# A change to a kernel

A Trainium2 kernel in raw Bass. Each change is traced through the code before it is run; then its result is given, and at the end why.

## The inputs

From the reference program:

~~~python
kernel_name = 'mk_prb_d2_jaxref_r8_d3ea71'
~~~

The reference program's inputs, by name, type and shape:

~~~text
L0_attn_x: float32 [8, 512, 128]
L0_attn_Wqkv: float32 [384, 128]
L0_attn_bqkv: float32 [384]
L0_attn_Wout: float32 [128, 128]
L0_attn_bout: float32 [128]
L0_attn_gamma: float32 [128]
L0_attn_beta: float32 [128]
L0_ffn_gate_w: float32 [8, 128]
L0_ffn_gate_up_w: float32 [8, 1024, 128]
L0_ffn_down_w: float32 [8, 128, 512]
L1_attn_Wz: float32 [2, 128, 128]
L1_attn_bz: float32 [2, 128]
L1_attn_Wh: float32 [2, 128, 128]
L1_attn_bh: float32 [2, 128]
L1_ffn_Wp: float32 [128, 128]
L1_ffn_sim_matrix: float32 [8, 128]
L1_ffn_temperature: float32 []
L1_ffn_W1: float32 [8, 128, 512]
L1_ffn_b1: float32 [8, 512]
L1_ffn_W2: float32 [8, 512, 128]
L1_ffn_b2: float32 [8, 128]
~~~

## The kernel

This version passes the check below. Parts that the changes do not touch are left out, as marked.

~~~python
import concourse.bass as bass
from concourse import mybir
from concourse.alu_op_type import AluOpType as ALU
from contextlib import ExitStack
P = 128
B, S, D = 8, 512, 128
NT = B * S // P
TPS = S // P
HT, HG = NT // 2, B // 2
H, HE = 16, 8
HV = HE + 1
QW = 2 * D + H * HV
E, F = 8, 512
FC = F // P
NBLK = 2 * NT + E - 1
NB = 2 * HT + E - 1
NS = 4
N0 = 2 * NB
ROW = D
FEAT_EPS = 1e-4
LN_EPS = 1e-5
NORM_EPS = 1e-12
LOADS = 4
TPL = NT // LOADS
NXG, NXT, NYB, NHT = 8, 3, 4, 3
NWS, W_AHEAD, T_AHEAD = 6, 4, 7
NEX = 8
LAG = 14
NX = NB + 12
BIG = 3.0e38
PIECE = 8
CHUNKS = 2 * HT // PIECE
DUMMY = 2 * NT * P
ROOT_SEED = float(0x5f3759df)
BEHIND = (1, 1, 2, 2)
RESULTS_AT = (None, 2, 3, 3)
RESULTS_ADD_AT = (5, 6, 8, 9)
STORE_AT = (13, 14, 15, 16)
# ... lines 39 to 56 stand in the diff
G_BANK, U_BANK, X_BANK, Y_BANK = 0, 1, 2, 3
M_BANK, T_BANK, S_BANK = 3, 4, 7
class Chain:
    def __init__(self, engine, sem):
        self.engine, self.sem, self.n = engine, sem, 0
    def add(self, ins):
        ins.then_inc(self.sem, 1)
        self.n += 1
    def wait(self):
        self.engine.wait_ge(self.sem, self.n)
    def link(self, ins):
        self.add(ins)
        self.wait()
def after(engine, sem, n):
    if n > 0:
        engine.wait_ge(sem, n)
def uses(n, slots, slot):
    return len(range(slot, n, slots))
def build(nc, x_d, wqkv_d, bqkv_d, wout_d, bout_d, gamma_d, beta_d, gatew_d, gu_d, dw_d,
          wz_d, bz_d, wh_d, bh_d, wp_d, sim_d, temp_d, w1_d, b1_d, w2_d, b2_d, list0_d, list1_d, res_d, out_d):
    fp32, bf16 = mybir.dt.float32, mybir.dt.bfloat16
    i32, u32 = mybir.dt.int32, mybir.dt.uint32
    ACT = mybir.ActivationFunctionType
    AX = mybir.AxisListType
    ctx = ExitStack()
    with ctx:
# ... lines 83 to 88 left out
        x = sb("x", [P, NT * D])
        xn = sb("xn", [P, NT * ROW])
        xnT = sb("xnT", [P, NT * P])
# ... lines 92 to 94 left out
        big = sb("big", [P, NT * QW])
# ... lines 96 to 129 left out
        sim = sb("sim", [E, D])
        simn = sb("simn", [E, 4])
        simT = sb("simT", [P, E])
        st = sb("st", [P, NT * 6])
        sto = st
        ln = sb("ln", [P, 8 * NT])
        lg = sb("lg", [P, HT * E])
        rs = [sb(f"rs{k}", [P, HT]) for k in range(8)]
        r9 = sb("r9", [P, E + 1])
        r8 = [sb(f"r8_{k}", [P, E]) for k in range(5)]
        r8i = [sb(f"r8i_{k}", [P, E], i32) for k in range(2)]
# ... lines 141 to 143 left out
        dsti = [sb(f"dsti{k}", [P, 2 * HT], i32) for k in range(2)]
        base, low, away = (sb(f"dst_{k}", [P, 2 * HT]) for k in ("base", "low", "away"))
        rows = [sb(f"rows{k}", [P, NB], i32) for k in range(2)]
        tokens = [sb(f"tokens{k}", [P, NB], i32) for k in range(2)]
        slot_wgt = [sb(f"slot_wgt{k}", [P, NB]) for k in range(2)]
        bexf = sb("bexf", [1, NB])
        bex = [sb(f"bex{s}", [1, NB], i32) for s in range(NS)]
# ... lines 151 to 162 left out
        rank = scr[:, 7680:7936]
# ... lines 164 to 180 left out
        def result(r, p):
            return yr[r % HG][p] if r < HG * (NS - 1) else y_tail[r % HG][p]
# ... lines 183 to 189 left out
        xs_in = sems("xs_in", NS)
# ... lines 191 to 193 left out
        var_ready, sqrt_ready, rstd_ready = sem("var_ready"), sem("sqrt_ready"), sem("rstd_ready")
        o_rstd = sem("o_rstd")
# ... lines 196 to 229 left out
        SMALL = [(wqkv, wqkv_d), (wout, wout_d), (gatew, gatew_d), (wz, wz_d), (wh, wh_d), (wps[:, 0:D], wp_d),
                 (bzh[:, 0:2], bz_d), (bzh[:, 2:4], bh_d), (sim, sim_d),
# ... lines 232 to 236 left out
        res_rows = res_d[0:2 * NT * P, :].rearrange("(t p) d -> p t d", p=P)
# ... lines 238 to 269 left out
        def xn_wait(engine, l, g):
            if l == 0:
                engine.wait_ge(xn_pool, 2 * (g + 1))
                engine.wait_ge(xn_act, 2 * (g + 1))
            else:
                engine.wait_ge(xn_dve, (TPS - 1) * (g + 1))
                engine.wait_ge(xn_act, HT + g + 1)
# ... lines 277 to 286 left out
        def gru_slot(k):
            a, i = divmod(k, B)
            return GRU_FROM[a] + 2 * i
        def gru_units(slot, behind):
            return [k for k in range(2 * B) if gru_slot(k) + behind == slot]
        def gru_outs(slot, behind):
            return [g for g in range(B) if GRU_FROM[g // HG] + GRU_OUT_AFTER[g % HG] + behind == slot]
        @block.sync
        def _(sp):
            for k in range(LOADS):
                sp.dma_start(group(x, k, TPL), x_rows[:, k * TPL:(k + 1) * TPL, :]).then_inc(x_in[k], 16)
            def store_tokens(l, g):
                xn_wait(sp, l, g)
# ... lines 300 to 319 left out
            def stage_stored(s):
                for slot in range(NYB):
                    sp.wait_ge(y_out[slot], 16 * uses((s + 1) * NB, NYB, slot))
            def load_results(s, k):
# ... lines 324 to 327 left out
                if r == 0:
                    attention_read(NT - 8)
                if 1 <= s < NS - 1:
                    sp.wait_ge(list_psum, s + 2)
                if r < HG * (NS - 1):
                    after(sp, y_added, r - HG + 1)
                for p in range(2):
                    sp.dma_start(group(result(r, p), 0), res_rows[:, p * NT + g * TPS:p * NT + (g + 1) * TPS, :])\
                        .then_inc(y_in[k] if s < NS - 1 else y_last[k], 16)
# ... lines 337 to 349 left out
            for s in range(NS):
# ... lines 351 to 353 left out
                for b in range(NB):
                    if b + W_AHEAD < NB:
                        load_weights(s, b + W_AHEAD)
                    if s in (1, 2):
                        for k in range(HG):
                            if b == AT[s]["store"][k]:
# ... lines 360 to 363 left out
                    if s == 1 and 12 <= b < 12 + E:
                        e = b - 12
                        if e == 0:
                            attention_read(NT)
                            load_bias()
                        sp.dma_start(w2[:, e * F:(e + 1) * F], w2_d[:, e * F:(e + 1) * F]).then_inc(w2_in, 16)
                    if s == NS - 1 and b in STORE_AT:
                        store_out(STORE_AT.index(b))
            sp.wait_ge(gate_psum, NS * NB)
            for k in range(HG):
                load_results(NS - 1, k)
# ... lines 375 to 378 left out
        def _(pool):
# ... lines 380 to 382 left out
            c.wait()
            def select(t, pattern, base, mult, op, value):
                c.add(pool.affine_select(out=t, in_=t, compare_op=op, fill=value, base=base, pattern=pattern,
# ... lines 386 to 391 left out
            c.wait()
            select(blocks, [[HE, H], [0, HV]], HE - 1, -1, ALU.is_ge, 0.0)
            for to, pattern, first, mult in ((lane, [[1, P]], 0, 0), (block_at, [[P, NB]], 0, 0), (dummy_row, [[P, NB]], DUMMY, 1),
                                             (token_row, [[NT * P, 2], [P, HT]], -DUMMY, 1)):
                c.add(pool.iota(to[:], pattern, base=first, channel_multiplier=mult, allow_small_or_imprecise_dtypes=True))
            c.add(pool.iota(rev[:], [[-1, E]], base=E, channel_multiplier=0, allow_small_or_imprecise_dtypes=True))
            c.wait()
            pool.memset(r9[:, 0:1], 0.0).then_inc(consts_ready, 1)
            def normalise(k):
                pool.wait_ge(rstd_ready, k + 1)
                for t in range(k * TPL, (k + 1) * TPL, 2):
                    pool.tensor_scalar(xn[:, t * ROW:t * ROW + D], x[:, t * D:(t + 1) * D], ln[:, t:t + 1],
                                       ln[:, NT + t:NT + t + 1], ALU.subtract, ALU.mult).then_inc(xn_pool, 1)
            normalise(0)
            normalise(1)
            values = big[:].rearrange("p (t c) -> p t c", c=QW)[:, :, 2 * D:QW].rearrange("p t (h c) -> p t h c", c=HV)
            pool.memset(values[:, :, :, HE], 1.0).then_inc(ones_ready, 1)
            def fetch(n):
                s, b = divmod(n, NB)
                if b == 0:
                    pool.wait_ge(list_read, s + 1)
                    pool.wait_ge(xs_in[s], 16 * HG)
                after(pool, xgT_psum, n - NXG + 1)
                pool.indirect_dma_start(xg[n % NXG], None, stores[s % 2],
                                        bass.IndirectOffsetOnAxis(ap=tokens[s % 2][:, b:b + 1].bitcast(u32), axis=0))\
                    .then_inc(xg_in[n % NXG], 16)
            def put_result(n):
                pool.wait_ge(y_ready, n + 1)
                pool.indirect_dma_start(res_d, bass.IndirectOffsetOnAxis(ap=rows[n // NB % 2][:, n % NB:n % NB + 1].bitcast(u32), axis=0),
                                        yb[n % NYB], None).then_inc(y_out[n % NYB], 16)
            normalise(2)
            normalise(3)
            for n in range(T_AHEAD):
                fetch(n)
            for s in range(NS):
# ... lines 427 to 434 stand in the diff
                    if s == 1 and b == 9:
                        pool.wait_ge(prod_ready, NT)
                        pool.wait_ge(state_psum, B * (TPS - 1))
                        pool.wait_ge(qT_psum, B)
                        pool.memset(b2r, 0.0).then_inc(b2r_zero, 1)
                    if b >= 1:
                        put_result(n - 1)
        @block.tensor
        def _(pe):
            mm, xpose = nc.tensor.matmul, nc.tensor.transpose
            pe.wait_ge(consts_ready, 1)
            pe.wait_ge(small_in, NSMALL)
            def cols(j, n=P):
                return slice(j * n, (j + 1) * n)
            def to_channels(l, g):
                n = l * B + g
                xn_wait(pe, l, g)
                after(pe, xT_ready, n - 1)
                at = 4 * l + g % 2
                for j in range(TPS):
                    t = g * TPS + j
# ... lines 456 to 482 left out
            def ranks(s):
# ... lines 484 to 547 left out
            def attention_step(b):
# ... lines 549 to 551 left out
                if b == 0:
                    bias_wait(pe, NT // 2 - 1)
# ... lines 554 to 561 left out
                if b < NT:
                    running(b)
                    update(b)
            def routers():
                pe.wait_ge(simn_ready, 1)
                pe.wait_ge(prod_ready, NT)
                xpose(bank[4][:, 0:E], sim[:], ident[0:E, 0:E])
# ... lines 569 to 581 left out
            def boundary(s, b):
# ... lines 583 to 587 left out
                for k in range(HG):
                    if at["xT"][k] == b:
# ... lines 590 to 595 left out
                for k in range(HG):
                    if at["proj"][k] == b:
                        to_router(g0 + k)
                route_side(s, b)
            def route_side(s, b):
                if AT[s]["ranks"] == b:
                    ranks(s + 1)
                for k in range(CHUNKS):
                    if AT[s]["chunks"][k] == b:
# ... lines 605 to 645 left out
            def ffn(s):
# ... lines 647 to 651 left out
                for b in range(NB + behind):
# ... lines 653 to 661 left out
                    if s < 2 and b < NB:
                        attention_step(n - LAG)
                    if s == 0:
                        if b + QKV_FROM < NT // 2:
# ... lines 666 to 700 left out
            def recurrence(slot):
                for k in gru_units(slot, 0):
                    gru(k)
                for a in range(2):
                    if slot == GRU_FROM[a] + 8:
                        xpose_comb(a)
                for g in gru_outs(slot, 0):
# ... lines 708 to 711 left out
            ranks(0)
# ... lines 713 to 725 left out
        def _(act):
# ... lines 727 to 731 left out
            def root(l, k):
                act.wait_ge(var_ready, l * LOADS + k + 1)
                ts = slice(k * TPL, (k + 1) * TPL)
                fn(ln[:, 4 * NT:5 * NT][:, ts], ln[:, 3 * NT:4 * NT][:, ts], ACT.Sqrt).then_inc(sqrt_ready, 1)
            def normalise(l, t):
                act.wait_ge(rstd_ready, LOADS + t // HT + 1 if l else t // TPL + 1)
                fn(xn[:, t * ROW:t * ROW + D], x[:, t * D:(t + 1) * D], ACT.Identity, bias=ln[:, 2 * NT + t:2 * NT + t + 1],
                   scale=ln[:, NT + t:NT + t + 1]).then_inc(xn_act, 1)
# ... lines 740 to 758 left out
            def gap(s):
                act.wait_ge(gap_ready, s + 1)
                fn(rs[5][:], rs[4][:], ACT.Tanh, scale=0.5).then_inc(gap_tanh, 1)
            root(0, 0)
            for k in range(2):
                for t in range(k * TPL + 1, (k + 1) * TPL, 2):
                    normalise(0, t)
                if k == 0:
                    root(0, 1)
            evict_xT(0, 0)
            evict_xT(0, 1)
            root(0, 2)
            root(0, 3)
# ... lines 772 to 774 left out
            for t in range(HT + 1, NT, 2):
# ... lines 776 to 778 left out
            gap(0)
# ... lines 780 to 799 left out
            def o_norm(t):
                act.wait_ge(o_rstd, t // HT + 1)
                o = attn_o[:, t * D:(t + 1) * D]
                fn(o, o, ACT.Identity, bias=ln[:, 2 * NT + t:2 * NT + t + 1], scale=ln[:, NT + t:NT + t + 1])\
# ... lines 804 to 839 left out
            def boundary_evictions(s, b):
                at, a = AT[s], s - 1
                for k in range(HG):
                    if b == at["xT_evict"][k]:
                        evict_xT(1, a * HG + k)
                for k in range(HG):
                    if b == at["proj_evict"][k]:
                        evict_router(a * HG + k)
            def boundary(s, b):
                at, a = AT[s], s - 1
                for k in range(HG):
                    if b == at["theirs"][k]:
                        normalise(1, a * HT + k * TPS + TPS - 1)
                if b == at["gap"]:
                    gap(s + 1)
# ... lines 855 to 872 left out
            def ffn(s):
# ... lines 874 to 877 left out
                for b in range(NB + behind):
                    n = first + b
                    if s < 2 and b < NB:
                        attention_step(n - LAG - 1)
# ... lines 882 to 893 left out
                    if b < NB:
# ... lines 895 to 898 left out
                        for a in range(2):
                            if n == GRU_FROM[a] + 9:
                                evict_combT(a)
                    if s == 0:
                        for u in EXP_AT.get(b, ()):
                            exponentials(u)
                        if b == AT[0]["gap"]:
                            gap(1)
                    for t in range(NT):
                        a = t // HT
                        if s < 2 and b < NB and n == O_NORM_AT[a] + t % HT // O_NORM_TILES[a]:
                            o_norm(t)
                    if s in (1, 2):
                        boundary(s, b)
            for s in range(NS):
                ffn(s)
        @block.vector
        def _(dve):
            v = nc.vector
            c = Chain(dve, dve_step)
            def variances(stats, k0, k1):
                st6 = stats[:, k0 * 6:k1 * 6].rearrange("p (t k) -> p t k", k=6)
# ... lines 921 to 931 stand in the diff
                c.link(v.tensor_tensor(out=t, in0=t, in1=value, op=ALU.mult))
                c.link(v.tensor_scalar(t, t, -0.5, 1.5, ALU.mult, ALU.add))
# ... lines 934 to 968 stand in the diff
                    ts = range(k * TPL, (k + 1) * TPL, 2)
                else:
                    dve.wait_ge(rstd_ready, LOADS + k // HG + 1)
                    ts = range(k * TPS, (k + 1) * TPS - 1)
                for t in ts:
                    v.tensor_scalar(xn[:, t * ROW:t * ROW + D], x[:, t * D:(t + 1) * D], ln[:, t:t + 1],
                                    ln[:, NT + t:NT + t + 1], ALU.subtract, ALU.mult).then_inc(xn_dve, 1)
            def per_tile(a):
                return a[:].unsqueeze(2).to_broadcast([P, HT, E])
            def picks(s):
                eq_, cand, oh1, L2, oh2, scan, dest = rt
                revb = rev[:].unsqueeze(1).to_broadcast([P, HT, E])
                for scores, best, oh, r in ((lg[:], rs[0], oh1, rs[1]), (L2, rs[2], oh2, rs[3])):
                    yield v.tensor_reduce(out=best[:], in_=three(scores), axis=AX.X, op=ALU.max)
                    yield v.tensor_tensor(out=three(eq_), in0=three(scores), in1=per_tile(best), op=ALU.is_equal)
                    yield v.tensor_tensor(out=three(cand), in0=three(eq_), in1=revb, op=ALU.mult)
                    yield v.tensor_reduce(out=r[:], in_=three(cand), axis=AX.X, op=ALU.max)
                    yield v.tensor_tensor(out=three(oh), in0=three(cand), in1=per_tile(r), op=ALU.is_equal)
                    if oh is oh1:
                        yield v.scalar_tensor_tensor(out=L2, in0=oh1, scalar=-BIG, in1=lg[:], op0=ALU.mult, op1=ALU.add)
                v.tensor_tensor(out=m16[:].rearrange("p (e t) -> p t e", e=E), in0=three(oh1), in1=three(oh2),
                                op=ALU.add).then_inc(picks_ready, 1)
                v.tensor_tensor(out=rs[4][:], in0=rs[2][:], in1=rs[0][:], op=ALU.subtract).then_inc(gap_ready, 1)
            def places(s):
# ... lines 993 to 995 left out
                v.tensor_copy(rank, at[:, 0:2 * HT * E]).then_inc(ranks_read, 1)
                dve.wait_ge(ranks_read, s + 1)
                before, tot = rank[:, 0:HT * E], rank[:, HT * E:2 * HT * E]
                yield v.tensor_tensor_scan(out=scan, data0=ones[:], data1=tot, initial=0.0, op0=ALU.mult, op1=ALU.add)
                ends = scan.rearrange("p (e t) -> p e t", e=E)
                yield v.tensor_copy(r9[:, 1:E + 1], ends[:, :, HT - 1])
                yield v.tensor_tensor(out=r8[0][:], in0=r9[:, 1:E + 1], in1=r9[:, 0:E], op=ALU.subtract)
                yield v.tensor_scalar(r8i[0][:], r8[0][:], float(P - 1), None, ALU.add)
                sh = P.bit_length() - 1
                yield v.tensor_scalar(r8i[1][:], r8i[0][:], sh, sh, ALU.logical_shift_right, ALU.logical_shift_left)
                yield v.tensor_copy(r8[1][:], r8i[1][:])
                yield v.tensor_tensor_scan(out=r8[2][:], data0=ones[:, 0:E], data1=r8[1][:], initial=0.0,
                                           op0=ALU.mult, op1=ALU.add)
                yield v.tensor_tensor(out=r8[3][:], in0=r8[2][:], in1=r8[1][:], op=ALU.subtract)
                yield v.tensor_tensor(out=r8[4][:], in0=r8[3][:], in1=r9[:, 0:E], op=ALU.subtract)
                yield v.tensor_tensor(out=scan, in0=scan, in1=tot, op=ALU.subtract)
                yield v.tensor_tensor(out=scan, in0=scan, in1=before, op=ALU.add)
                yield v.tensor_tensor(out=dest.rearrange("p (e t) -> p e t", e=E), in0=ends,
# ... lines 1014 to 1016 left out
                c.add(v.tensor_scalar(w0, rs[5][:], -0.5, 0.5, ALU.mult, ALU.add))
                c.add(v.tensor_scalar(w1, rs[5][:], 0.5, 0.5, ALU.mult, ALU.add))
                for k, oh in enumerate((oh1, oh2)):
                    yield v.tensor_tensor(out=three(cand), in0=three(oh),
                                          in1=dest.rearrange("p (e t) -> p t e", e=E), op=ALU.mult)
                    yield v.tensor_reduce(out=dst[:, k * HT:(k + 1) * HT], in_=three(cand), axis=AX.X, op=ALU.add)
            def experts(s):
                eq_, cand, oh1, L2, oh2, scan, dest = rt
                w0, w1 = wgt[s % 2][:, 0:HT], wgt[s % 2][:, HT:2 * HT]
                yield v.tensor_tensor(out=three(cmpb), in0=block_at[0:1, :].unsqueeze(2).to_broadcast([1, NB, E]),
                                      in1=r8[2][0:1, :].unsqueeze(1).to_broadcast([1, NB, E]), op=ALU.is_ge)
                yield v.tensor_reduce(out=bexf[:], in_=three(cmpb), axis=AX.X, op=ALU.add)
                v.tensor_scalar(bex[s][:], bexf[:], float(E - 1), None, ALU.min).then_inc(blocks_ready, 1)
                if s >= 2:
                    after(dve, combT_psum, s - 2)
                    yield v.tensor_tensor(out=three(eq_), in0=three(oh1), in1=w0.unsqueeze(2).to_broadcast([P, HT, E]),
                                          op=ALU.mult)
                    yield v.tensor_tensor(out=three(cand), in0=three(oh2), in1=w1.unsqueeze(2).to_broadcast([P, HT, E]),
                                          op=ALU.mult)
                    c.wait()
                    v.tensor_tensor(out=comb, in0=eq_, in1=cand, op=ALU.add).then_inc(comb_ready, 1)
            def build_list(s):
# ... lines 1039 to 1044 left out
                if s >= 2:
                    dve.wait_ge(y_added, (s - 1) * HG)
                    dve.wait_ge(prod_ready, NT)
                yield v.tensor_copy(dsti[0][:], dst[:])
                yield v.tensor_scalar(dsti[1][:], dsti[0][:], sh, sh, ALU.logical_shift_right, ALU.logical_shift_left)
                yield v.tensor_copy(base[:], dsti[1][:])
                yield v.tensor_tensor(out=low[:], in0=dst[:], in1=base[:], op=ALU.subtract)
                yield v.scalar_tensor_tensor(out=away[:], in0=token_row[:], scalar=float(s % 2 * HT * P), in1=dst[:], op0=ALU.add,
                                             op1=ALU.subtract)
                for k in range(CHUNKS):
                    mine = slice(k * PIECE, (k + 1) * PIECE)
                    at, to = pick[:, mine, 0:NB], pick[:, mine, NB:2 * NB]
                    yield v.tensor_tensor(out=to, in0=block_at[:].unsqueeze(1).to_broadcast([P, PIECE, NB]),
                                          in1=per_token(base[:, mine], NB), op=ALU.is_equal)
                    yield v.tensor_tensor(out=at, in0=to, in1=per_token(away[:, mine], NB), op=ALU.mult)
                    yield v.tensor_tensor(out=to, in0=to, in1=per_token(wgt[s % 2][:, mine], NB), op=ALU.mult)
                    c.wait()
                    ins = v.tensor_tensor(out=hot[:, mine, :], in0=lane[:].unsqueeze(1).to_broadcast([P, PIECE, P]),
                                          in1=per_token(low[:, mine], P), op=ALU.is_equal)
                    ins.then_inc(list_built, 1)
                    yield True
            def read_list(s):
                dve.wait_ge(list_psum, s + 1)
                out = bank[(M_BANK, 7)[s // 2]]
                v.tensor_copy(slot_wgt[s % 2][:], out[:, NB:2 * NB])
                yield v.tensor_tensor(out=rows[s % 2][:], in0=out[:, 0:NB], in1=dummy_row[:], op=ALU.add)
                v.tensor_scalar(tokens[s % 2][:], rows[s % 2][:], HT * P - 1, None, ALU.bitwise_and).then_inc(list_read, 1)
            def advance(steps, n=99):
                for _ in range(n):
                    c.wait()
                    ins = next(steps, None)
                    if ins is None:
                        return
                    if ins is not True:
# ... lines 1079 to 1090 stand in the diff
            c.add(v.tensor_scalar(bzh2[:, 2:3], tempb[:], 0.0, 0.5, ALU.mult, ALU.add))
            c.add(v.tensor_scalar(wz[:, D:2 * D], wz[:, D:2 * D], -0.5, None, ALU.mult))
            c.add(v.tensor_scalar(wh[:, 0:D], wh[:, 0:D], 2.0, None, ALU.mult))
            c.add(v.tensor_scalar(wh[:, D:2 * D], wh[:, D:2 * D], -1.0, None, ALU.mult))
            c.add(v.reciprocal(rtemp[:], tempb[:]))
            v.tensor_scalar(bqkv_part, bqkvb, 1.0 / P, None, ALU.mult).then_inc(bias_spread, 1)
            def read_scores(a):
                dve.wait_ge(scored, (a + 1) * HG)
                v.tensor_copy(lg[:], bank[X_BANK][:, 0:HT * E]).then_inc(score_read, 1)
                dve.wait_ge(score_read, a + 1)
            def bias(u):
                dve.wait_ge(qkv_psum, u + 1)
                pair = QKV_BANKS[u % 2]
                src = ps[:, pair * 512:(pair + 2) * 512].rearrange("p (t c) -> p t c", t=2)
                v.tensor_tensor(out=pair_cols(u, 0, 2 * D), in0=src[:, :, 0:2 * D],
                                in1=bqkvb[:, 0:2 * D].unsqueeze(1).to_broadcast([P, 2, 2 * D]), op=ALU.add)
                for k in range(2):
                    ins = v.tensor_tensor(out=heads(value_cols(2 * u + k), HV)[:, :, 0:HE],
                                          in0=heads(src[:, k, 2 * D:3 * D]), in1=heads(bqkvb[:, 2 * D:3 * D]), op=ALU.add)
                ins.then_inc(qkv_biased, 1)
            def feature(u):
                qk = pair_cols(u, 0, 2 * D)
                dve.wait_ge(feat_exp, u + 1)
                v.tensor_scalar(qk, qk, FEAT_EPS, FEAT_EPS, ALU.add, ALU.max).then_inc(feat_max, 1)
                dve.wait_ge(feat_max, u + 1)
# ... lines 1116 to 1122 stand in the diff
            advance(build_list(0))
            advance(experts(0))
# ... lines 1125 to 1134 stand in the diff
                c.wait()
                v.tensor_tensor(out=pr.rearrange("p (h f e) -> p h f e", h=H, f=HV),
                                in0=tri_out.rearrange("p (h f e) -> p h f e", h=H, f=HV),
                                in1=heads(query_cols(t)).unsqueeze(2).to_broadcast([P, H, HV, HE]),
                                op=ALU.mult).then_inc(prod_ready, 1)
            def reduce(t):
                g, j = divmod(t, TPS)
                dve.wait_ge(prod_ready, t + 1)
                c.add(v.tensor_reduce(out=red[g % 2][:, j * H * HV:(j + 1) * H * HV], in_=heads(pr), axis=AX.X,
                                      op=ALU.add))
            def mask(t):
                g, j = divmod(t, TPS)
                if j == TPS - 1:
                    return
                dve.wait_ge(state_psum, g * (TPS - 1) + j + 1)
                after(dve, inter_psum, g)
                v.tensor_tensor(out=stt[j], in0=bank[S_BANK][:, 0:H * HV], in1=smask[:], op=ALU.mult).then_inc(state_ready, 1)
            def add_states(g):
                later = red[g % 2][:, H * HV:TPS * H * HV]
                dve.wait_ge(inter_psum, g + 1)
                c.wait()
                v.tensor_tensor(out=later, in0=later, in1=bank[M_BANK][:, 0:(TPS - 1) * H * HV], op=ALU.add)\
                    .then_inc(sums_ready, 1)
            def divide(g):
                sums = heads(red[g % 2], HV)
                dve.wait_ge(sums_ready, g + 1)
                c.link(v.tensor_scalar(den[:], sums[:, :, HE], FEAT_EPS * HE ** 0.5, None, ALU.add))
                c.link(v.reciprocal(den[:], den[:]))
                after(dve, aT_psum, g)
                v.tensor_tensor(out=heads(att), in0=sums[:, :, 0:HE], in1=den[:].unsqueeze(2).to_broadcast([P, TPS * H, HE]),
                                op=ALU.mult).then_inc(att_ready, 1)
            def evict_o(g):
                dve.wait_ge(o_psum, g + 1)
                v.tensor_tensor(out=group(attn_o, g), in0=group(bank[M_BANK], 0),
                                in1=boutb[:].unsqueeze(1).to_broadcast([P, TPS, D]), op=ALU.add).then_inc(o_ready, 1)
            def o_stats(g):
# ... lines 1171 to 1181 stand in the diff
                g, j = divmod(b, TPS)
                if j == 0 and 1 <= g <= B:
                    add_states(g - 1)
                if j == 1 and 1 <= g <= B:
                    divide(g - 1)
                if j == 3 and 1 <= g <= B:
# ... lines 1188 to 1196 stand in the diff
                    query(b)
                    mask(b)
                    reduce(b)
            def add_beta(g):
                xn_wait(dve, 0, g)
                c.wait()
                c.add(v.tensor_tensor(out=group(x, g), in0=group(x, g), in1=betab[:].unsqueeze(1).to_broadcast([P, TPS, D]),
                                      op=ALU.add))
            def add_attention(g, half):
                o = group(attn_o, g)
                c.wait()
                if half == 0:
                    dve.wait_ge(o_normed, (g + 1) * TPS)
# ... lines 1210 to 1216 stand in the diff
                    for half in range(2):
                        if slot == ADD_ATTENTION_AT[g] + half:
                            add_attention(g, half)
            def add_results(s, k):
                r = s * HG + k
                g = r % B
                if s < 2:
                    dve.wait_ge(attn_added, g + 1)
                else:
                    dve.wait_ge(gruT_added, g + 1)
                if s < NS - 1:
                    dve.wait_ge(y_in[k], 32 * (s + 1))
                else:
                    dve.wait_ge(y_last[k], 32)
                c.wait()
                xk = x[:, g * S:(g + 1) * S]
                c.link(v.tensor_tensor(out=xk, in0=xk, in1=result(r, 0), op=ALU.add))
                v.tensor_tensor(out=xk, in0=xk, in1=result(r, 1), op=ALU.add).then_inc(y_added, 1)
            def square_sums(g):
                dve.wait_ge(proj_ready, g + 1)
                k = g % HG
                v.tensor_reduce(out=rs[7][:, k * TPS:(k + 1) * TPS], in_=heads(sq[g % 2], D), axis=AX.X, op=ALU.add)\
                    .then_inc(proj_read, 1)
# ... lines 1240 to 1246 stand in the diff
            def boundary(s, b, steps):
                at, a = AT[s], s - 1
                if s == 1 and b == 8:
                    dve.wait_ge(simT_psum, 1)
                    v.tensor_copy(simT[:], bank[4][:, 0:E])
                    v.tensor_copy(wpT[:], bank[4][:, P:2 * P]).then_inc(simT_ready, 1)
                if s == 1 and b == 10:
                    dve.wait_ge(simT_psum, 2)
                    dve.wait_ge(b1T_psum, 1)
                    v.tensor_copy(b1T[:], bank[4][:, P:P + E * FC]).then_inc(b1T_ready, 1)
                    v.tensor_copy(wps[:, D:D + E], bank[4][:, 0:E]).then_inc(simT_ready, 1)
                for k in range(HG):
                    if b == at["add"][k]:
                        add_results(a, k)
                for k in range(2):
                    if b == at["moments"][k]:
# ... lines 1263 to 1271 stand in the diff
                for k in range(HG):
                    if b == at["squares"][k]:
                        square_sums(a * HG + k)
                if b == at["scaled"]:
                    router_scale(a)
                route_side(s, b, steps)
            def route_side(s, b, steps):
                at = AT[s]
                first, (choice, place, build) = at["build"], steps
                if b < at["ranked"]:
                    if b > at["scaled"]:
                        advance(choice, at["pace"])
                elif at["ranked"] <= b < first:
                    advance(place, at["pace"])
                elif b == first:
                    advance(place)
                    advance(build, 5)
                elif first < b <= first + CHUNKS:
                    advance(build, 4)
                elif b == at["listed"]:
                    advance(build)
                    advance(read_list(s + 1))
                elif b == at["listed"] + 1:
                    advance(experts(s + 1))
            def head_side(b):
                if b in FEATURES_AT:
# ... lines 1298 to 1305 stand in the diff
                dve.wait_ge(up_psum, n + 1)
                dve.wait_ge(act_ready, n + 1)
                after(dve, y_psum, n - NHT + 1)
                v.tensor_tensor(out=hT[n % NHT], in0=bank[U_BANK], in1=fa[n % 2], op=ALU.mult).then_inc(hT_ready, 1)
            def inner_bias(n, e):
                dve.wait_ge(gate_psum, n + 1)
                dve.wait_ge(hT_ready, n - 1)
                v.tensor_tensor(out=fa[n % 2].rearrange("p (c t) -> p c t", c=FC),
                                in0=bank[(G_BANK, U_BANK)[n % 2]].rearrange("p (c t) -> p c t", c=FC),
                                in1=b1T[:, bass.ds(e * FC, FC)].unsqueeze(2).to_broadcast([P, FC, P]),
                                op=ALU.add).then_inc(pre_ready, 1)
            def gru_step(k):
                l, g = order[k]
                s = k % 2
                dve.wait_ge(gru_act, k + 1)
                v.scalar_tensor_tensor(out=gs[s], in0=bank[5 + k % 2], scalar=bzh2[:, l:l + 1], in1=gs[s],
                                       op0=ALU.add, op1=ALU.max).then_inc(gru_read, 1)
                dve.wait_ge(gru_read, k + 1)
                c.link(v.scalar_tensor_tensor(out=gz[s], in0=ga[s], scalar=-1.0, in1=gs[s], op0=ALU.add, op1=ALU.mult))
                if l:
                    after(dve, gruT_psum, g - 1)
                elif unit[0, g] >= 2 and (1, g - 2) in unit:
# ... lines 1328 to 1335 left out
            def recurrence(slot):
                for k in gru_units(slot, 3):
                    gru_step(k)
                for g in gru_outs(slot, 1):
                    gru_add(g)
            def ffn(s):
                first = s * NB
                steps = (picks(s + 1), places(s + 1), build_list(s + 1)) if s < NS - 1 else None
# ... lines 1344 to 1348 left out
                for b in range(NB):
# ... lines 1350 to 1354 left out
                    if s < 2:
                        attention_step(n - LAG)
                    if s == 0:
                        head_side(b)
                        route_side(0, b, steps)
                    elif s < NS - 1:
                        boundary(s, b, steps)
                    elif b in RESULTS_ADD_AT:
                        add_results(NS - 2, RESULTS_ADD_AT.index(b))
# ... lines 1364 to 1371 left out
            for k in range(HG):
                add_results(NS - 1, k)
def kernel(**inputs):
    import numpy as _np
    import concourse.bacc as _bacc
    from concourse import mybir as _mybir
    from concourse.bass_utils import run_bass_kernel_spmd as _run
    a = {k: _np.asarray(v) for k, v in inputs.items()}
    wqkv = a["L0_attn_Wqkv"]
    laid = {
# ... lines 1382 to 1391 left out
        "wp": a["L1_ffn_Wp"].T, "sim": a["L1_ffn_sim_matrix"], "temp": a["L1_ffn_temperature"].reshape(1),
        "w1": a["L1_ffn_W1"].transpose(1, 0, 2).reshape(128, -1), "b1": a["L1_ffn_b1"].reshape(-1),
        "w2": a["L1_ffn_W2"].reshape(8, 4, 128, 128).transpose(2, 0, 1, 3).reshape(128, -1),
        "b2": a["L1_ffn_b2"].reshape(-1),
# ... lines 1396 to 1405 left out
    args.append(nc.dram_tensor("results", ((2 * NT + NBLK) * P, D), f32, kind="Internal").ap())
    args.append(nc.dram_tensor("out", (B, S, D), f32, kind="ExternalOutput").ap())
    build(nc, *args)
    return _run(nc, [arrays], core_ids=[0]).results[0]["out"]
~~~

## The check

Each version is built for the chip and then run in the instruction-level simulator with its race detector on. The run must end, and the outputs must be finite and agree with the reference within bounds. A version can fail by a data race, a semaphore race, a deadlock, NaN or inf, wrong values, a read of memory that it has not written, or a refusal by the build. The simulator fills memory that was never written with NaN and refuses most reads of bytes that still belong to an earlier tile.

## Change 1, to the kernel above

~~~diff
--- before.py
+++ after.py
@@ -39,18 +39,19 @@
 QKV_FROM = 4
 FEATURES_AT = (0, 1, 2, 3, 12, 13) + tuple(range(15, 35, 2))
 EXP_AT = {7: range(4, 10), 20: range(10, 16)}
-O_SCALES_AT = (LAG + 21, LAG + 37)
-O_NORM_AT = (LAG + 22, LAG + 39)
+O_SCALES_AT = (range(LAG + 21, LAG + 26), range(LAG + 40, LAG + 45))
+O_NORM_AT = (LAG + 26, LAG + 45)
+ROUTER_NORM_AT = range(16, 21)
 O_NORM_TILES = (4, 2)
-ADD_ATTENTION_AT = (LAG + 23, LAG + 25, LAG + 27, LAG + 29, NB + 31, NB + 33, NB + 35, NB + 37)
+ADD_ATTENTION_AT = (LAG + 27, LAG + 28, LAG + 30, LAG + 32, NB + 31, NB + 33, NB + 35, NB + 37)
 ADD_BETA_AT = (4, 5, 6, 12, 2 * NB, 2 * NB + 1, 2 * NB + 2, 2 * NB + 3)
 AT = {0: dict(scaled=-1, pace=6, ranks=2, gap=3, ranked=3, build=6, chunks=(8, 9, 10, 11), listed=12),
-      1: dict(add=(5, 7, 9, 10), moments=(10, 11), scales=12, mine=(13, 13, 14, 14), theirs=(13, 13, 14, 14), store=(15, 16, 16, 17),
-              xT=(14, 14, 15, 15), xT_evict=(15, 15, 16, 16), proj=(15, 16, 17, 18), proj_evict=(16, 17, 18, 19),
-              squares=(16, 17, 18, 19), scaled=19, pace=7, ranks=22, gap=22, ranked=23, build=25, chunks=(27, 28, 29, 30), listed=31),
-      2: dict(add=(5, 6, 8, 9), moments=(7, 10), scales=12, mine=(13, 14, 15, 15), theirs=(13, 14, 15, 15), store=(16, 17, 18, 18),
-              xT=(14, 15, 16, 16), xT_evict=(15, 16, 17, 17), proj=(15, 16, 17, 18), proj_evict=(16, 17, 18, 19),
-              squares=(16, 17, 18, 19), scaled=19, pace=5, ranks=23, gap=23, ranked=24, build=27, chunks=(29, 30, 31, 32), listed=33)}
+      1: dict(add=(5, 7, 9, 10), moments=(11, 12), scales=(13, 14, 15), mine=(16, 16, 17, 17), theirs=(16, 16, 17, 17), store=(18, 19, 19, 20),
+              xT=(17, 17, 18, 18), xT_evict=(18, 18, 19, 19), proj=(18, 19, 20, 21), proj_evict=(19, 20, 21, 22),
+              squares=(19, 20, 21, 22), scaled=22, pace=7, ranks=25, gap=25, ranked=26, build=28, chunks=(30, 31, 32, 33), listed=34),
+      2: dict(add=(5, 6, 8, 9), moments=(10, 11), scales=(12, 13, 14), mine=(15, 15, 16, 16), theirs=(15, 15, 16, 16), store=(17, 18, 18, 19),
+              xT=(16, 16, 17, 17), xT_evict=(17, 17, 18, 18), proj=(17, 18, 19, 20), proj_evict=(18, 19, 20, 21),
+              squares=(18, 19, 20, 21), scaled=21, pace=6, ranks=25, gap=25, ranked=26, build=28, chunks=(30, 31, 32, 33), listed=34)}
 GRU_FROM = (NB + 25, 3 * NB - 4)
 GRU_OUT_AFTER = (10, 13, 16, 18)
 QKV_BANKS = (4, 6)
@@ -427,8 +428,12 @@
                 for b in range(NB + 1):
                     n = s * NB + b
                     i = n - LAG
-                    if b < NB and n + T_AHEAD < NS * NB:
+                    if b < NB - T_AHEAD:
                         fetch(n + T_AHEAD)
+                    elif s < NS - 1:
+                        for k in range(T_AHEAD):
+                            if b == NB - 4 + k // 2:
+                                fetch((s + 1) * NB + k)
                     if s < 2 and b < NB:
                         if 0 <= i + 2 < NT and by_pool(i + 2):
                             outer(pool, i + 2).then_inc(kvx_pool, 1)
@@ -921,11 +926,11 @@
                 mean, var, a, b2, m2 = (ln[:, k * NT + k0:k * NT + k1] for k in (0, 3, 5, 6, 7))
                 c.add(v.tensor_tensor(out=a, in0=st6[:, :, 1], in1=st6[:, :, 4], op=ALU.add))
                 c.add(v.tensor_tensor(out=b2, in0=st6[:, :, 1], in1=st6[:, :, 4], op=ALU.subtract))
-                c.link(v.tensor_tensor(out=m2, in0=st6[:, :, 2], in1=st6[:, :, 5], op=ALU.add))
+                yield v.tensor_tensor(out=m2, in0=st6[:, :, 2], in1=st6[:, :, 5], op=ALU.add)
                 c.add(v.tensor_scalar(mean, a, 0.5, None, ALU.mult))
-                c.link(v.tensor_tensor(out=b2, in0=b2, in1=b2, op=ALU.mult))
-                c.link(v.scalar_tensor_tensor(out=m2, in0=b2, scalar=D / 4.0, in1=m2, op0=ALU.mult, op1=ALU.add))
-                return v.tensor_scalar(var, m2, 1.0 / D, LN_EPS, ALU.mult, ALU.add)
+                yield v.tensor_tensor(out=b2, in0=b2, in1=b2, op=ALU.mult)
+                yield v.scalar_tensor_tensor(out=m2, in0=b2, scalar=D / 4.0, in1=m2, op0=ALU.mult, op1=ALU.add)
+                yield v.tensor_scalar(var, m2, 1.0 / D, LN_EPS, ALU.mult, ALU.add)
             def inverse_root(r, root, value, t):
                 c.link(v.reciprocal(r, root))
                 c.link(v.tensor_tensor(out=t, in0=r, in1=r, op=ALU.mult))
@@ -934,35 +939,37 @@
                 c.link(v.tensor_tensor(out=r, in0=r, in1=t, op=ALU.mult))
             def inverse_root_bits(r, value, t, half):
                 c.add(v.tensor_scalar(half, value, -0.5, None, ALU.mult))
-                c.link(v.tensor_scalar(t.bitcast(i32), value.bitcast(i32), 1, None, ALU.logical_shift_right))
-                c.link(v.tensor_scalar(r.bitcast(i32), t.bitcast(i32), -1.0, ROOT_SEED, ALU.mult, ALU.add))
+                yield v.tensor_scalar(t.bitcast(i32), value.bitcast(i32), 1, None, ALU.logical_shift_right)
+                yield v.tensor_scalar(r.bitcast(i32), t.bitcast(i32), -1.0, ROOT_SEED, ALU.mult, ALU.add)
                 for _ in range(3):
-                    c.link(v.tensor_tensor(out=t, in0=r, in1=r, op=ALU.mult))
-                    c.link(v.tensor_tensor(out=t, in0=t, in1=half, op=ALU.mult))
-                    c.link(v.scalar_tensor_tensor(out=r, in0=t, scalar=1.5, in1=r, op0=ALU.add, op1=ALU.mult))
-            def rstds(k0, k1, bits=False):
+                    yield v.tensor_tensor(out=t, in0=r, in1=r, op=ALU.mult)
+                    yield v.tensor_tensor(out=t, in0=t, in1=half, op=ALU.mult)
+                    yield v.scalar_tensor_tensor(out=r, in0=t, scalar=1.5, in1=r, op0=ALU.add, op1=ALU.mult)
+            def rstds(k0, k1):
                 mean, rstd, shift, var, root, t = (ln[:, k * NT + k0:k * NT + k1] for k in (0, 1, 2, 3, 4, 5))
-                if bits:
-                    c.wait()
-                    inverse_root_bits(rstd, var, t, root)
-                else:
-                    inverse_root(rstd, root, var, t)
+                inverse_root(rstd, root, var, t)
                 return v.scalar_tensor_tensor(out=shift, in0=mean, scalar=-1.0, in1=rstd, op0=ALU.mult, op1=ALU.mult)
-            def moments(l, k):
+            def half_scales(a, ready):
+                k0, k1 = a * HT, (a + 1) * HT
+                mean, rstd, shift, var, half, t = (ln[:, k * NT + k0:k * NT + k1] for k in (0, 1, 2, 3, 4, 5))
+                yield from variances(st, k0, k1)
+                yield from inverse_root_bits(rstd, var, t, half)
+                v.scalar_tensor_tensor(out=shift, in0=mean, scalar=-1.0, in1=rstd, op0=ALU.mult, op1=ALU.mult)\
+                    .then_inc(ready, 1)
+            def moments(k):
                 for t in range(k * TPL, (k + 1) * TPL):
                     c.add(v.bn_stats(st[:, t * 6:(t + 1) * 6], x[:, t * D:(t + 1) * D]))
+            def first_variances(k):
+                moments(k)
+                steps = variances(st, k * TPL, (k + 1) * TPL)
+                for _ in range(3):
+                    c.wait()
+                    c.add(next(steps))
                 c.wait()
-                last = variances(st, k * TPL, (k + 1) * TPL)
-                if l == 0:
-                    last.then_inc(var_ready, 1)
-                else:
-                    c.add(last)
-            def scales(l, k):
-                if l == 0:
-                    dve.wait_ge(sqrt_ready, k + 1)
-                    rstds(k * TPL, (k + 1) * TPL).then_inc(rstd_ready, 1)
-                else:
-                    rstds(k * HT, (k + 1) * HT, bits=True).then_inc(rstd_ready, 1)
+                next(steps).then_inc(var_ready, 1)
+            def first_scales(k):
+                dve.wait_ge(sqrt_ready, k + 1)
+                rstds(k * TPL, (k + 1) * TPL).then_inc(rstd_ready, 1)
             def normalise(l, k):
                 if l == 0:
                     dve.wait_ge(rstd_ready, k + 1)
@@ -1079,12 +1086,12 @@
                         c.add(ins)
             for k in range(2):
                 dve.wait_ge(x_in[k], 16)
-                moments(0, k)
-            scales(0, 0)
-            scales(0, 1)
+                first_variances(k)
+            first_scales(0)
+            first_scales(1)
             for k in range(2, 4):
                 dve.wait_ge(x_in[k], 16)
-                moments(0, k)
+                first_variances(k)
             dve.wait_ge(small_in, NSMALL)
             c.link(v.tensor_scalar(bzh2[:, 0:2], bzh[:, 2:4], 2.0, 1.0, ALU.mult, ALU.add))
             c.add(v.tensor_scalar(bzh[:], bzh[:], 0.5, None, ALU.mult))
@@ -1116,7 +1123,7 @@
                 v.scalar_tensor_tensor(out=qk, in0=ex[u % NEX].rearrange("p (t c) -> p t c", t=2), scalar=1.0, in1=qk,
                                        op0=ALU.min, op1=ALU.add).then_inc(feat_ready, 1)
             for k in (2, 3):
-                scales(0, k)
+                first_scales(k)
             read_scores(0)
             advance(picks(0))
             advance(places(0))
@@ -1125,10 +1132,10 @@
             read_scores(1)
             advance(read_list(0))
             def router_norm():
-                c.link(v.tensor_tensor(out=rank[0:E, 0:D], in0=sim[:], in1=sim[:], op=ALU.mult))
-                c.link(v.tensor_reduce(out=simn[:, 3:4], in_=rank[0:E, 0:D], axis=AX.X, op=ALU.add))
-                c.link(v.tensor_scalar(simn[:, 0:1], simn[:, 3:4], NORM_EPS * NORM_EPS, None, ALU.max))
-                inverse_root_bits(simn[:, 2:3], simn[:, 0:1], simn[:, 1:2], simn[:, 3:4])
+                yield v.tensor_tensor(out=rank[0:E, 0:D], in0=sim[:], in1=sim[:], op=ALU.mult)
+                yield v.tensor_reduce(out=simn[:, 3:4], in_=rank[0:E, 0:D], axis=AX.X, op=ALU.add)
+                yield v.tensor_scalar(simn[:, 0:1], simn[:, 3:4], NORM_EPS * NORM_EPS, None, ALU.max)
+                yield from inverse_root_bits(simn[:, 2:3], simn[:, 0:1], simn[:, 1:2], simn[:, 3:4])
                 v.tensor_scalar(sim[:], sim[:], simn[:, 2:3], None, ALU.mult).then_inc(simn_ready, 1)
             def query(t):
                 dve.wait_ge(tri_psum, t + 1)
@@ -1171,11 +1178,6 @@
                 dve.wait_ge(o_ready, g + 1)
                 for t in range(g * TPS, (g + 1) * TPS):
                     c.add(v.bn_stats(sto[:, t * 6:(t + 1) * 6], attn_o[:, t * D:(t + 1) * D]))
-            def o_scales(a):
-                xn_wait(dve, 0, (a + 1) * HG - 1)
-                c.wait()
-                c.add(variances(sto, a * HT, (a + 1) * HT))
-                rstds(a * HT, (a + 1) * HT, bits=True).then_inc(o_rstd, 1)
             def attention_step(b):
                 if b < -2:
                     return
@@ -1188,9 +1190,6 @@
                     evict_o(g - 1)
                 if j == 0 and 2 <= g <= B + 1:
                     o_stats(g - 2)
-                for a in range(2):
-                    if b + LAG == O_SCALES_AT[a]:
-                        o_scales(a)
                 if b + 2 < NT and not by_pool(b + 2):
                     outer(v, b + 2).then_inc(kvx_ready, 1)
                 if 0 <= b < NT:
@@ -1210,7 +1209,15 @@
                     c.add(v.tensor_tensor(out=o, in0=o, in1=gammab[:].unsqueeze(1).to_broadcast([P, TPS, D]), op=ALU.mult))
                 else:
                     v.tensor_tensor(out=group(x, g), in0=group(x, g), in1=o, op=ALU.add).then_inc(attn_added, 1)
+            norm = router_norm()
+            out_norm = [half_scales(a, o_rstd) for a in range(2)]
+            second_norm = [half_scales(a, rstd_ready) for a in range(2)]
             def residual(slot):
+                for a in range(2):
+                    if slot in O_SCALES_AT[a]:
+                        if slot == O_SCALES_AT[a][0]:
+                            xn_wait(dve, 0, (a + 1) * HG - 1)
+                        advance(out_norm[a], 3)
                 for g in range(B):
                     if slot == ADD_BETA_AT[g]:
                         add_beta(g)
@@ -1240,7 +1247,8 @@
             def router_scale(a):
                 dve.wait_ge(proj_read, (a + 1) * HG)
                 c.link(v.tensor_scalar(rs[0][:], rs[7][:], NORM_EPS * NORM_EPS, None, ALU.max))
-                inverse_root_bits(rs[1][:], rs[0][:], rs[3][:], rs[2][:])
+                for ins in inverse_root_bits(rs[1][:], rs[0][:], rs[3][:], rs[2][:]):
+                    c.link(ins)
                 c.link(v.tensor_scalar(rs[3][:], rs[1][:], rtemp[:], None, ALU.mult))
                 c.link(v.tensor_tensor(out=three(lg[:]), in0=three(lg[:]),
                                        in1=rs[3][:].unsqueeze(2).to_broadcast([P, HT, E]), op=ALU.mult))
@@ -1263,9 +1271,9 @@
                         dve.wait_ge(y_added, a * HG + 2 * (k + 1))
                         if k == 0:
                             dve.wait_ge(xs_in[a], 16 * HG)
-                        moments(1, 2 * a + k)
-                if b == at["scales"]:
-                    scales(1, a)
+                        moments(2 * a + k)
+                if b in at["scales"]:
+                    advance(second_norm[a], 5)
                 for k in range(HG):
                     if b == at["mine"][k]:
                         normalise(1, a * HG + k)
@@ -1298,8 +1306,8 @@
                     feature(FEATURES_AT.index(b))
                 if b + QKV_FROM < NT // 2:
                     bias(b + QKV_FROM)
-                if b == 13:
-                    router_norm()
+                if b in ROUTER_NORM_AT:
+                    advance(norm, 3)
             def load_expert(s, b):
                 return dve.value_load(bex[s][0:1, b:b + 1], min_val=0, max_val=E - 1)
             def product(n):
~~~

### Trace

1. The diff, hunk by hunk:
 - Constants: `O_SCALES_AT` becomes two ranges of five slots, `O_NORM_AT`, `ADD_ATTENTION_AT` and the `AT` tables move, `ROUTER_NORM_AT` is new, and `scales` becomes a tuple of three steps.
 - Pool: fetches at the stage end move; touches `xg`, `tokens`, `list_read`, `xs_in`.
 - `variances` and `inverse_root_bits` become generators; touch `ln`, `st`, `simn`, `rs`.
 - `rstds` loses `bits`; `half_scales`, `first_variances`, `first_scales` are new; touch `var_ready`, `sqrt_ready`, `rstd_ready`, `o_rstd`.
 - Startup calls are renamed.
 - `router_norm` becomes a generator over `rank`, `simn`, `sim`, `simn_ready`.
 - `o_scales` and its call leave `attention_step`; `residual` advances `out_norm`.
 - `router_scale` links every yielded instruction.
 - `boundary` advances `second_norm` by 5; `head_side` advances `norm` by 3.

2. Numbers: NT = 32, HT = 16, HG = 4, NB = 2*16+7 = 39, LAG = 14, T_AHEAD = 7, NXG = 8.

3. Pool fetches. Is each block fetched exactly once and in order? In stage 0, `b < 32` covers blocks 7 to 38. Then `b == NB - 4 + k // 2` gives b = 35 for k = 0, 1; b = 36 for 2, 3; b = 37 for 4, 5; b = 38 for 6. These are blocks 39 to 45, and stage 1 at b = 0 continues with 46. In stage 3 the branch `s < NS - 1` is false and fetches stop at 155. The ring wait `after(pool, xgT_psum, n - NXG + 1)` for block 45 asks for 38, blocks that do not depend on block 39. At b = 38 that is met by PE work already fed, since block 38 was fetched at b = 31. The list of the next stage is read by DVE at `listed` = 34 in stages 1 and 2 and 12 in stage 0; the first fetch of it comes at pool step 35, with its waits on `list_read` and `xs_in` kept. This closes with no cycle in the printed lines.

4. Startup. `first_variances` performs three `next` calls with a wait before each and `c.add` after each, then `c.wait()` and a fourth `next`, which returns the `var` instruction carrying `then_inc(var_ready, 1)`. `variances` yields m2, b2, m2, var: four. ScalarE's `root` waits var_ready 1 to 4 and gets four increments. `first_scales` waits `sqrt_ready` and increments `rstd_ready` once per k. The count is 4 = LOADS, and the dependencies between steps are linked through the chain. Sound. The removed `c.wait()` of the bits branch is replaced by the one in `advance`.

5. `router_scale`: `for ins in inverse_root_bits(...)` resumes after each `c.link(ins)`, so `half` (a `c.add`) is covered by the next link before its first use. The loop runs to exhaustion. Sound.

6. `router_norm` pacing. Does it reach its last line? Yields: three of its own, then `inverse_root_bits`: the shift, the seed, and 3 iterations of three, so 2 + 9 = 11. That is 14 yields. `sim` is scaled and `simn_ready` incremented during the 15th `next`. `ROUTER_NORM_AT = range(16, 21)` has five steps of `advance(norm, 3)`, giving 15 `next` calls. The 15th runs the tail and returns None. `simn_ready` reaches 1. The count just suffices. Whether other users of the `scr` area overlap `rank` in steps 16 to 20 stands in lines left out.

7. `half_scales` pacing, the same question. Its yields are 4 from `variances` (m2, b2 squared, m2, var) and 11 from `inverse_root_bits`: 15 in all. The closing instruction, `v.scalar_tensor_tensor(out=shift, ...)` with `.then_inc(ready, 1)`, stands after the 15th yield, so the generator issues it only on the 16th `next`.

8. How many `next` calls does `out_norm[0]` get? `O_SCALES_AT[0] = range(35, 40)`: slots 35, 36, 37, 38, 39. Each runs `advance(out_norm[0], 3)`, whose body is `for _ in range(n): c.wait(); ins = next(steps, None)`, adding what is returned. By hand: slot 35 takes yields 1 to 3 (m2, b2, m2); slot 36 takes var, shift, seed; slot 37 the first Newton iteration; slot 38 the second; slot 39 the third, yields 13 to 15. At slot 39 the third `next` returns the 15th yield, `r`. The loop ends there with the generator suspended before the `shift` line. Total 15, one short.

9. Could another place finish it? `out_norm` is a new name, so unchanged lines left out of the page cannot name it; the only printed use is in `residual`, guarded by `slot in O_SCALES_AT[a]`. Slot 40 is not in the range; the first range belongs to a = 0 and `range(54, 59)` to a = 1. The calls of `residual` stand in left-out lines; its tests for `add_beta` and `add_attention` would repeat their additions if a slot were visited twice, so one visit per slot is what the code relies on. `out_norm[1]` likewise gets 15 calls.

10. What depends on it? ScalarE's `o_norm(t)` begins `act.wait_ge(o_rstd, t // HT + 1)`. At n = `O_NORM_AT[0]` = 14+26 = 40, t = 0 waits for `o_rstd` >= 1. The old `o_scales` incremented it in one call; that call is removed. Now the semaphore stays 0. ScalarE stops in stage 1, b = 1. DVE reaches `add_attention` at slot 41, whose `dve.wait_ge(o_normed, (g + 1) * TPS)` asks for 4 and receives nothing, as ScalarE is in order. PE and the pool queue then run out of activations and results, too.

11. `second_norm`: `advance(second_norm[a], 5)` on three steps, (13, 14, 15) and (12, 13, 14), is again 15 `next` calls against 16. `rstd_ready` would stay at 4, and `normalise(1, k)` on DVE waits for `LOADS + k // HG + 1` = 5. This is a second stop of the same kind, behind the first.

12. Is anything bad met before slot 40? `o_stats(3)` runs at attention step b = 20, slot 34, before slot 35, and `advance` waits on the chain before reading `st`. `xn_wait(dve, 0, 3)` is kept at the first slot of the range, before `ln` is rewritten. Second-layer `moments(0)` writes `st` only at slot 39+11 = 50, after the last read of its columns in slots 35 to 37. No race appears in the printed lines, and every operand keeps its former form.

13. Weighing: the missing 16th `next` is certain on every schedule and leaves `o_rstd` at 0 for ever, while the scratch overlap of step 6 is only an unseen possibility. The forecast is a hang, with ScalarE on `o_rstd` and DVE on `o_normed`.

Verdict before the run: it deadlocks (chance of passing: 3 in 100).

### Result

The version deadlocked.

~~~text
DeadlockException: Deadlock detected!
simulate(): machine quiescent with 10 timeline(s) still parked — deadlock:
  Core 0: ACT is stuck at I-14292 (Activation, kernel.py:808): o_rstd (Sem130) is 0 and must be >= 1. Nothing found on this core adds to it.
  Core 0: SP is stuck at I-19245 (FusedRegOps, just before kernel.py:319): up_psum (Sem189) is 42 and must be >= 43. PE I-6955 (Matmult, kernel.py:635) would add 1, but comes 29 instructions after I-19662, where PE is stuck; 35 more instructions would add to it.
  Core 0: DVE is stuck at I-16699 (EventSemaphore, just before kernel.py:1317): act_ready (Sem190) is 41 and must be >= 42. ACT I-14306 (Activation, kernel.py:831) would add 1, but comes 8 instructions after I-14292, where ACT is stuck; 36 more instructions would add to it.
  Core 0: PE is stuck at I-19662 (FusedRegOps, just before kernel.py:648): xgT_ready (Sem187) is 43 and must be >= 44. ACT I-14303 (Activation, kernel.py:817) would add 1, but comes 6 instructions after I-14292, where ACT is stuck; 112 more instructions would add to it.
  Core 0: PL is stuck at I-3063 (RegisterMove, just before kernel.py:421): y_ready (Sem194) is 40 and mu
~~~

## Trying a fix

Steps 7 to 10 found this: ACT's `o_rstd` (Sem130), 0 against 1, is the increment behind the sixteenth `next`, while five advances of 3 give fifteen. Step 11 names the same slip in `second_norm`. Both need a sixteenth `next`; larger paces supply it within the same slots.

~~~diff
--- before.py
+++ after.py
@@ -1218,5 +1218,5 @@
                         if slot == O_SCALES_AT[a][0]:
                             xn_wait(dve, 0, (a + 1) * HG - 1)
-                        advance(out_norm[a], 3)
+                        advance(out_norm[a], 4)
                 for g in range(B):
                     if slot == ADD_BETA_AT[g]:
@@ -1274,5 +1274,5 @@
                         moments(2 * a + k)
                 if b in at["scales"]:
-                    advance(second_norm[a], 5)
+                    advance(second_norm[a], 6)
                 for k in range(HG):
                     if b == at["mine"][k]:
~~~

`out_norm` issues its tail as the sixteenth call, at slots 38 and 57, ahead of `O_NORM_AT` at 40 and 59. `second_norm` issues its tail in the third step, before normalisation. Further calls return None harmlessly, and the chain waits remain. The columns of `ln` and `st` in use stay disjoint or ordered. The risk left is a fault hidden behind the hang, chiefly an overlap of `rank` in left-out scratch, or a semaphore race in the moved tables. Chance of passing: 84 in 100.

The patched version deadlocked.

~~~text
DeadlockException: Deadlock detected!
simulate(): machine quiescent with 5 timeline(s) still parked — deadlock:
  Core 0: PE waits for DVE, DVE waits for PE.
  Core 0: PE is stuck at I-8399 (EventSemaphore, just before kernel.py:690): ranks_read (Sem145) is 2 and must be >= 3. DVE I-17107 (TensorCopy, kernel.py:1003) would add 1, but comes 3 instructions after I-17103, where DVE is stuck; 1 more instruction would add to it.
  Core 0: DVE is stuck at I-17103 (EventSemaphore, just before kernel.py:1317): up_psum (Sem189) is 65 and must be >= 66. PE I-8426 (Matmult, kernel.py:635) would add 1, but comes 16 instructions after I-8399, where PE is stuck; 12 more instructions would add to it.
[cut]
~~~

### A second try, on top of the first

The first fault is gone: `o_rstd` no longer appears, and another one that it hid shows. PE wants `ranks_read` (Sem145) at 3. Its third increment is the copy in `places(2)`, DVE stage 1, `ranked` = 26, slot 39+26 = 65. Just ahead DVE waits for `up_psum` 66, which PE supplies only after its own wait. The change moved `ranked` from 23 to 26 but left `GRU_FROM[0]` at slot 64; it had been two slots later. Line 690 is likely inside `gru`. The same slip follows: `experts(2)` moved from slot 71 to 74, past `xpose_comb(0)` at 64+8 = 72. The repair has to shift the first recurrence by three too; moving `ranked` alone would leave the second collision. The message is cut.

~~~diff
--- before.py
+++ after.py
@@ -53,5 +53,5 @@
               xT=(16, 16, 17, 17), xT_evict=(17, 17, 18, 18), proj=(17, 18, 19, 20), proj_evict=(18, 19, 20, 21),
               squares=(18, 19, 20, 21), scaled=21, pace=6, ranks=25, gap=25, ranked=26, build=28, chunks=(30, 31, 32, 33), listed=34)}
-GRU_FROM = (NB + 25, 3 * NB - 4)
+GRU_FROM = (NB + 28, 3 * NB - 4)
 GRU_OUT_AFTER = (10, 13, 16, 18)
 QKV_BANKS = (4, 6)
~~~

The first recurrence starts at slot 67, two past the rank copy, and `xpose_comb(0)` comes at 75, one past `experts(2)` at 74, as before the change. The last outputs fall at slot 85, far ahead of the second start at 113 and the additions that need them. The risk is that line 690 belongs to something else, or that units crossing slot 78 into stage 2 meet an unseen bank or buffer order. Chance of passing: 74 in 100.

The patched version passed the check.

The run confirms both repairs together; the patched version was not run on a chip. The patch cures the faults and gives up the original start of the first recurrence, now three slots later. "has to shift the first recurrence by three" is too strong: three restores the old distances, and no run shows that fewer fail. The wait inside `gru` and the collision at `xpose_comb(0)` are guesses at left-out lines. No run tested the `second_norm` hunk alone.

## Why change 1 failed

By the code, a generator's tail runs only on the `next` after its last yield. The old `o_scales` issued all its instructions and the increment in one call, so no count of portions mattered.

The second fault is a cycle: each of two in-order queues waits ahead of the instruction that the other needs. Before the change DVE issued the rank copy in slot 62, before `GRU_FROM[0]` at 64, which likely kept the two apart.

A chip would hang too (not run): in change 1 the awaited increments are never issued, and once they are supplied the two queues block each other.

The trace in hindsight. Steps 7 and 8 decided the first deadlock, and the result confirms steps 9 and 10 on `o_rstd`. Steps 10 and 13 place DVE wrongly: "DVE reaches `add_attention` at slot 41" and "DVE on `o_normed`". The message has DVE waiting for `act_ready` to go from 41 to 42, which fits `product(41)`, so the `o_normed` wait was not reached. Step 12 says "the last read of its columns in slots 35 to 37"; all reads of `st` are issued by the first `next`, the yielded `m2` line included, so they fall in slot 35. Its conclusion holds.

No run tests the shortage of step 11. Step 6 left the overlap of `rank` to left-out lines; the patched version keeps that part unchanged and passed. The trace never compared the moved `ranked` and `listed` with the unmoved `GRU_FROM`, and the first try's run showed the deadlock that this left.

To carry over. When a block with a final semaphore increment becomes a generator advanced in fixed portions, count the yields plus one for the tail and compare with slots times portion. When a schedule table moves, compare it with every slot constant that did not move.
